# A change to a kernel

A Trainium2 kernel in Tile. Each change is traced through the code before it is run; then its result is given, and at the end why.

## The inputs

From the reference program:

~~~python
kernel_name = 'mk_decoder_postln_d2_seqx_r4_f333b7'
~~~

The reference program's inputs, by name, type and shape:

~~~text
x: float32 [4, 512, 512]
ctx_1024: float32 [4, 512, 256]
fside_BxSx2_0: float32 [4, 512, 2]
L0_attn_Wq: float32 [512, 512]
L0_attn_bq: float32 [512]
L0_attn_Wk: float32 [512, 512]
L0_attn_bk: float32 [512]
L0_attn_Wv: float32 [512, 512]
L0_attn_bv: float32 [512]
L0_attn_Wo: float32 [512, 512]
L0_attn_bo: float32 [512]
L0_xattn_Wq: float32 [128, 256]
L0_xattn_bq: float32 [128]
L0_xattn_Wk: float32 [128, 256]
L0_xattn_bk: float32 [128]
L0_ffn_down_w: float32 [512, 256]
L0_ffn_down_b: float32 [256]
L0_ffn_up_w: float32 [256, 512]
L0_ffn_up_b: float32 [512]
L0_ffn_router_w: float32 [512, 8]
L0_ffn_router_b: float32 [8]
L0_ffn_shared_w1: float32 [256, 256]
L0_ffn_shared_b1: float32 [256]
L0_ffn_shared_w2: float32 [256, 256]
L0_ffn_shared_b2: float32 [256]
L0_ffn_core_w: float32 [512, 512]
L0_ffn_core_b: float32 [512]
L0_ffn_e0_w1: float32 [256, 256]
L0_ffn_e0_b1: float32 [256]
L0_ffn_e0_w2: float32 [256, 256]
L0_ffn_e0_b2: float32 [256]
L0_ffn_e1_w1: float32 [256, 512]
L0_ffn_e1_b1: float32 [512]
L0_ffn_e1_w2: float32 [512, 256]
L0_ffn_e1_b2: float32 [256]
L0_ffn_e2_w1: float32 [256, 768]
L0_ffn_e2_b1: float32 [768]
L0_ffn_e2_w2: float32 [768, 256]
L0_ffn_e2_b2: float32 [256]
L0_ffn_e3_w1: float32 [256, 1024]
L0_ffn_e3_b1: float32 [1024]
L0_ffn_e3_w2: float32 [1024, 256]
L0_ffn_e3_b2: float32 [256]
L0_ffn_e4_w1: float32 [256, 256]
L0_ffn_e4_b1: float32 [256]
L0_ffn_e4_w2: float32 [256, 256]
L0_ffn_e4_b2: float32 [256]
L0_ffn_e5_w1: float32 [256, 512]
L0_ffn_e5_b1: float32 [512]
L0_ffn_e5_w2: float32 [512, 256]
L0_ffn_e5_b2: float32 [256]
L0_ffn_e6_w1: float32 [256, 768]
L0_ffn_e6_b1: float32 [768]
L0_ffn_e6_w2: float32 [768, 256]
L0_ffn_e6_b2: float32 [256]
L0_ffn_e7_w1: float32 [256, 1024]
L0_ffn_e7_b1: float32 [1024]
L0_ffn_e7_w2: float32 [1024, 256]
L0_ffn_e7_b2: float32 [256]
L1_attn_Wqkv: float32 [512, 3072]
L1_attn_Wo: float32 [2048, 512]
L1_xattn_Wq: float32 [512, 512]
L1_xattn_Wkv: float32 [256, 1024]
L1_xattn_Wout: float32 [512, 512]
L1_xattn_bout: float32 [512]
L1_ffn_w_gate: float32 [2048, 512]
L1_ffn_w_up: float32 [2048, 512]
L1_ffn_w_down: float32 [512, 2048]
~~~

## The kernel

This version passes the check below. Parts that the changes do not touch are left out, as marked.

~~~python
from contextlib import ExitStack
import numpy as np
import concourse.bass as bass
import concourse.tile as tile
from concourse import mybir
from concourse._compat import with_exitstack
F32 = mybir.dt.float32
BF16 = mybir.dt.bfloat16
I32 = mybir.dt.int32
AF = mybir.ActivationFunctionType
ALU = mybir.AluOpType
AX = mybir.AxisListType
PSUM = bass.MemoryType.PSUM
P = 128
B, S, F = 4, 512, 512
T = B * S
CTX = 256
L = 256
HID = [256, 512, 768, 1024, 256, 512, 768, 1024]
N_EXP = len(HID)
COST_LAMBDA = 1e-07
H1 = 16
D1 = 128
INNER = 2048
LN_EPS = 1e-05
Q_EPS = 1e-05
MASK_NEG = -2.3819763e38
ROOT_GUESS = float(0x5F3759DF)
ROUND = 12582912.0
TWO_PI_HI = 6.28125
TWO_PI_LO = float(np.float64(2 * np.pi) - 6.28125)
PI_IN = 3.1415925
C_ID, C_COST, C_EVEN, C_ODD, C_FC, C_FS, C_B2W, C_ROW0, C_ROW1, C_BELOW, C_BASE = (
    0, 128, 136, 137, 138, 139, 140, 141, 142, 143, 271)
N_CONST = C_MASK = 279
C_LT = C_MASK + 128
ROOM, BLOCK, MORE = T, 512, 384
B_Q, B_K, B_XQ, B_XK, B_DOWN, B_E1 = 0, 4, 8, 9, 10, 12
N_HCH = sum(HID) // P
N_COLS = B_E1 + N_HCH + L // P
R_BV, R_BO, R_CORE, R_UP, R_OUT = range(5)
# ... lines 42 to 66 left out
    cos, sin = np.cos(ang), np.sin(ang)
# ... lines 68 to 70 left out
def decoder_kernel(ctx: ExitStack, tc: tile.TileContext, a: dict, out: bass.AP):
    nc = tc.nc
    wp = ctx.enter_context(tc.tile_pool(name="weights", bufs=10))
    xp = ctx.enter_context(tc.tile_pool(name="resid", bufs=1))
    cp = ctx.enter_context(tc.tile_pool(name="const", bufs=1))
    ap = ctx.enter_context(tc.tile_pool(name="act", bufs=1))
    tp = ctx.enter_context(tc.tile_pool(name="tmp", bufs=4))
    sp = ctx.enter_context(tc.tile_pool(name="small", bufs=2))
    dp = ctx.enter_context(tc.tile_pool(name="lists", bufs=1, space=bass.MemoryType.DRAM))
    pools, held = {}, ExitStack()
    def open_pools(space_of):
        held.close()
        pools.clear()
        for name, (bufs, space) in space_of.items():
            kind = {"space": PSUM} if space else {}
            pools[name] = held.enter_context(tc.tile_pool(name=name, bufs=bufs, **kind))
    WIDE = {"pp": (1, False), "ps_s": (3, True), "ps_t": (2, True), "ps_m": (3, True)}
    ctx.callback(held.close)
    V, A, G, PE = nc.vector, nc.scalar, nc.gpsimd, nc.tensor
    def act(tag, free, bufs=1, dtype=F32):
        return ap.tile([P, *free], dtype, tag=tag, name=tag, bufs=bufs)
    def tmp(dtype=F32):
        return tp.tile([P, 512], dtype, tag="tmp", name="tmp")
    def small(n, tag, bufs=2):
        return sp.tile([P, n], F32, tag=tag, name=tag, bufs=bufs)
    def prob(tag, free, bufs, dtype=F32):
        return pools["pp"].tile([P, *free], dtype, tag=tag, name=tag, bufs=bufs)
    def pss():
        return pools["ps_s"].tile([P, 512], F32, tag="s", name="ps_s")
    def pst(dtype=F32):
        if "ps_t" not in pools:
            return psm(dtype)
        return pools["ps_t"].tile([P, 512], dtype, tag="t", name="ps_t")
    def psm(dtype=F32):
        return pools["ps_m"].tile([P, 512], dtype, tag="m", name="ps_m")
    def psb():
        return pools["ps_b"].tile([P, 2, 512], F32, tag="b", name="ps_b")
    def weight(free=(2048,), dtype=F32):
        return wp.tile([P, *free], dtype, tag="w", name="w")
    def load(src, free):
        w = weight(free)
        nc.sync.dma_start(w, src)
        return w
    def rows(w):
        return w.rearrange("(k p) n -> p k n", p=P)
    def tk(t):
        return slice(t * P, (t + 1) * P)
    def cols(b):
        return slice(b * S, (b + 1) * S)
    def mm(ps, lhs, rhs):
        n = len(lhs)
        for i, (x, y) in enumerate(zip(lhs, rhs)):
            PE.matmul(ps, lhsT=x, rhs=y, start=(i == 0), stop=(i == n - 1))
    kc = cp.tile([P, N_CONST], F32, tag="kc", name="kc")
    nc.sync.dma_start(kc, a["k_cols"][:, :N_CONST])
    bc = cp.tile([P, N_COLS], F32, tag="bc", name="bc")
    nc.sync.dma_start(bc, a["b_cols"])
    ident = kc[:, C_ID:C_ID + P]
    identb = cp.tile([P, P], BF16, tag="identb", name="identb")
    V.tensor_copy(identb, ident)
    ones = cp.tile([P, P], F32, tag="ones", name="ones")
    G.memset(ones, 1.0)
    def bias_row(i):
        t = ap.tile([P, 512], F32, tag="bias", name="bias", bufs=2)
        nc.sync.dma_start(t, a["b_rows"][i].partition_broadcast(P))
        return t
    def load_xt(b):
        xt = act("xT", [4, S])
        nc.sync.dma_start(xt, rows(a["xT"])[:, :, cols(b)])
        return xt
    xt0 = load_xt(0)
# ... lines 142 to 147 left out
    X = []
    for t in range(T // P):
        x = xp.tile([P, F], F32, tag=f"x{t}", name=f"x{t}")
        nc.sync.dma_start(x, a["x"][tk(t), :])
        X.append(x)
    hidden_of = dp.tile([N_EXP * ROOM, L], F32, tag="hidden", name="hidden")
    result_of = dp.tile([N_EXP * ROOM, L], F32, tag="result", name="result")
    zeros = weight()
    G.memset(zeros, 0.0)
    def clear(i):
        per = N_EXP * ROOM // 16
        for x in (hidden_of, result_of):
            nc.sync.dma_start(x[i * per:(i + 1) * per, :].rearrange("(p r) n -> p (r n)", p=P), zeros)
# ... lines 161 to 164 left out
    def tile_moments(b, i):
        if i == 0:
            moments[b] = small(8, "mv"), small(4, "rstd")
        mv = moments[b][0]
        st = sp.tile([P, 6], F32, tag="bn", name="bn")
        V.bn_stats(st, X[4 * b + i])
        V.bn_aggr(mv[:, 2 * i:2 * i + 2], st)
    def inverse_roots(b, tiles=slice(0, 4)):
        mv, y = moments[b][0], moments[b][1][:, tiles]
        v, t = small(4, "var")[:, tiles], small(4, "newton")[:, tiles]
        G.tensor_scalar(v, mv.rearrange("p (t s) -> p t s", s=2)[:, tiles, 1], LN_EPS, None, ALU.add)
        G.tensor_scalar(y.bitcast(I32), v.bitcast(I32), -0.5, ROOT_GUESS, ALU.mult, ALU.add)
        G.tensor_scalar(v, v, -0.5, None, ALU.mult)
        for _ in range(3):
            G.tensor_tensor(t, v, y, ALU.mult)
            G.tensor_tensor(t, t, y, ALU.mult)
            G.tensor_scalar(t, t, 1.5, None, ALU.add)
            G.tensor_tensor(y, y, t, ALU.mult)
    def normalise_tile(b, i, engine=V):
        mv, rstd = moments[b]
        x = X[4 * b + i]
        engine.tensor_scalar(x, x, mv[:, 2 * i:2 * i + 1], rstd[:, i:i + 1], ALU.subtract, ALU.mult)
    def table_roots(b, tiles=slice(0, 4)):
        mv, rstd = moments[b][0], moments[b][1][:, tiles]
        A.activation(rstd, mv.rearrange("p (t s) -> p t s", s=2)[:, tiles, 1], AF.Sqrt, bias=LN_EPS)
        V.reciprocal(rstd, rstd)
    def layernorm(b):
        for i in range(4):
            tile_moments(b, i)
        table_roots(b)
        for i in range(4):
            normalise_tile(b, i)
    def transposed(b):
        xt = act("xT", [4, S])
        for k in range(4):
            pt = pst()
            for t in range(4):
                PE.transpose(pt[:, tk(t)], X[4 * b + t][:, tk(k)], ident)
            if k % 2:
                V.tensor_copy(xt[:, k, :], pt)
            else:
                A.copy(xt[:, k, :], pt)
        return xt
    def pipelined(heads, first, second):
        held = None
        for h in heads:
            got = first(h)
            if held is not None:
                second(*held)
            held = (h, got)
        second(*held)
    def add_projection(b, lhs, rhs):
        for t in range(4):
            ps = psm()
            mm(ps, [x[:, tk(t)] for x in lhs], rhs)
            V.tensor_tensor(X[4 * b + t], X[4 * b + t], ps, ALU.add)
    def chunks(w):
        return [w[:, k, :] for k in range(w.shape[1])]
    def l0_attn(xt0):
# ... lines 224 to 227 left out
        def half(i):
            return slice(64 * i, 64 * i + 64)
        def prep_values(b):
            for t in range(4):
                G.tensor_tensor(X[4 * b + t], X[4 * b + t], bo, ALU.add)
            v = prob("v", [4, F], 1)
            for t in range(4):
                ps = psm()
                mm(ps, [st["xt"][:, k, tk(t)] for k in range(4)], chunks(w_v))
                V.tensor_tensor(v[:, t, :], ps, bv, ALU.add)
            st["v"] = v
# ... lines 239 to 253 left out
        def scores(n, qi):
# ... lines 255 to 261 left out
            for i in range(2):
                j = slice(2 * qi + i, 2 * qi + i + 1)
                V.tensor_reduce(nmax[:, j], s[i], AX.X, ALU.max, negate=True)
                p = probs[qi, i] = prob("P", [S], 12)
                A.activation(p, s[i], AF.Exp, bias=nmax[:, j], accum_out=sums[:, j])
        def normalise(n, qi):
            probs, sums, _ = soft[n]
            V.reciprocal(sums[:, 2 * qi:2 * qi + 2], sums[:, 2 * qi:2 * qi + 2])
            for i in range(2):
                p = probs[qi, i]
                V.tensor_scalar(p, p, sums[:, 2 * qi + i:2 * qi + i + 1], None, ALU.mult)
        def turn(n, qi, i):
            if (n, i) not in turned:
                turned[n, i] = prob(f"PT{i}", [4, S], 1)
            p, pt = soft[n][0][qi, i], pst()
            for c in range(4):
                PE.transpose(pt[:, tk(c)], p[:, tk(c)], ident)
            dst = turned[n, i][:, :, tk(qi)]
            src = pt.rearrange("p (c q) -> p c q", c=4)
            if i:
                A.copy(dst, src)
            else:
                V.tensor_copy(dst, src)
        def values(n):
            b, m = pairs[n]
            if m == 0:
                st["ft"] = act("attnT", [4, S])
            av = psm()
            for c in range(4):
                for i in range(2):
                    h = 2 * m + i
                    PE.matmul(av[half(i), :], lhsT=st["v"][:, c, 64 * h:64 * h + 64],
                              rhs=turned[n, i][:, c, :], start=(c == 0), stop=(c == 3))
            A.copy(st["ft"][:, m, :], av)
            del turned[n, 0], turned[n, 1], soft[n]
        N = len(pairs)
# ... lines 298 to 306 left out
        for n, (b, m) in enumerate(pairs):
            for step in range(4):
# ... lines 309 to 312 left out
                if n + 2 < N:
                    project(n + 2, step)
                if n + 1 < N and step:
                    normalise(n + 1, step - 1)
            if m == 1 and b + 1 < B:
                st["xt"] = load_xt(b + 1)
            clear(n)
# ... lines 320 to 330 left out
    def l0_xattn(lhs, rhs):
        ctx_of, qk, soft, turned, columns = {}, {}, {}, {}, {}
        def load_ctx(b):
            if b == 0:
                c = [ap.tile([P, S], F32, tag="bias", name="ctx", bufs=2) for _ in range(2)]
            else:
                c = chunks(prob("v", [4, S], 1))[:2]
            for k in range(2):
                nc.sync.dma_start(c[k], rows(a["ctxT"])[:, k, cols(b)])
            ctx_of[b] = c
        def project(b):
            c, ps = ctx_of.pop(b), [pss(), pss()]
            q, k = qk[b] = prob("q", [S], 2), prob("k", [S], 2)
            for i in range(2):
                mm(ps[i], chunks(w_x0[:, i]), c)
            V.tensor_scalar(q, ps[0], bc[:, B_XQ:B_XQ + 1], None, ALU.add)
            A.activation(k, ps[1], AF.Identity, bias=bc[:, B_XK:B_XK + 1])
        def scores(b):
            q, k = qk.pop(b)
            soft[b] = probs, sums = [], small(4, "sums", 3)
            nmax = small(4, "nmax", 3)
            for qi in range(4):
                s = pss()
                PE.matmul(s, lhsT=q[:, tk(qi)], rhs=k, start=True, stop=True)
                V.tensor_reduce(nmax[:, qi:qi + 1], s, AX.X, ALU.max, negate=True)
                probs.append(prob("P", [S], 12))
                A.activation(probs[qi], s, AF.Exp, bias=nmax[:, qi:qi + 1], accum_out=sums[:, qi:qi + 1])
        def normalise(b, qi):
            probs, sums = soft[b]
            V.reciprocal(sums[:, qi:qi + 1], sums[:, qi:qi + 1])
            V.tensor_scalar(probs[qi], probs[qi], sums[:, qi:qi + 1], None, ALU.mult)
        def turn(b):
            probs, dst = soft.pop(b)[0], prob(f"PT{b % 2}", [4, S], 1)
            for c in range(4):
                pt = pst()
                for qi in range(4):
                    PE.transpose(pt[:, tk(qi)], probs[qi][:, tk(c)], ident)
                (A.copy if c % 2 else V.tensor_copy)(dst[:, c, :], pt)
            turned[b] = chunks(dst)
        def turn_residual(b):
            xt = act("attnT" if b % 2 else "xT", [4, S])
            for k in range(4):
                pt = pst()
                for t in range(4):
                    PE.transpose(pt[:, tk(t)], X[4 * b + t][:, tk(k)], ident)
                (V.tensor_copy if k % 2 else A.copy)(xt[:, k, :], pt)
            columns[b] = chunks(xt)
        load_ctx(0)
        load_ctx(1)
        before = None
        with tc.manual_schedule(engines={nc.tensor.engine, nc.vector.engine, nc.scalar.engine}):
            for b in range(-1, B):
                own, left, right = (b, columns.pop(b), turned.pop(b)) if b >= 0 else (B - 1, lhs, rhs)
                more = b + 1 < B
                for t in range(4):
                    ps, x = psm(), X[4 * own + t]
                    mm(ps, [y[:, tk(t)] for y in left], right)
                    if t == 2 and more:
                        for qi in range(4):
                            normalise(b + 1, qi)
                    V.tensor_tensor(x, x, ps, ALU.add)
                    if more:
                        (project, scores, turn_residual, turn)[t](b + 1)
                    if t == 0 and 0 <= b < B - 2:
                        load_ctx(b + 2)
                    tile_moments(own, t)
                    if before is not None:
                        normalise_tile(before, t)
                inverse_roots(own)
# ... lines 400 to 402 left out
    turned = dp.tile([P, 2, S], F32, tag="turned", name="turned")
    def sine(dst, ps, freq, shift):
        x, n = tmp(), tmp()
        V.tensor_scalar(x, ps, freq, shift, ALU.mult, ALU.add)
        V.tensor_scalar(n, x, 1.0 / (2.0 * np.pi), ROUND, ALU.mult, ALU.add)
        V.tensor_scalar(n, n, ROUND, None, ALU.subtract)
        V.scalar_tensor_tensor(x, n, -TWO_PI_HI, x, ALU.mult, ALU.add)
        V.scalar_tensor_tensor(x, n, -TWO_PI_LO, x, ALU.mult, ALU.add)
        V.tensor_scalar(x, x, PI_IN, -PI_IN, ALU.min, ALU.max)
        A.activation(dst, x, AF.Sin)
    def all_angles():
        pos = ap.tile([2 * B, S], F32, tag="bias", name="pos", bufs=2)
        pos_of = tmp()[:2 * B, :P]
        nc.sync.dma_start(pos_of, a["k_pos"])
        for b in range(B):
            nc.sync.dma_start(pos[2 * b:2 * b + 2, :], a["posT"][:, cols(b)])
        ps = psm()
        PE.matmul(ps, lhsT=pos_of, rhs=pos, start=True, stop=True)
        for i, (freq, shift) in enumerate(((C_FC, float(np.pi / 2)), (C_FS, 0.0))):
            x = tmp()
            sine(x, ps, kc[:, freq:freq + 1], shift)
            A.dma_start(turned[:, i, :], x)
    def load_ffn0():
        core = load(rows(a["L0_ffn_core_w"]), (4, F))
        du = weight()
        down = du[:, :1024].rearrange("p (k n) -> p k n", k=4)
        up = du[:, 1024:].rearrange("p (k n) -> p k n", k=2)
        nc.sync.dma_start(down, rows(a["L0_ffn_down_w"]))
        nc.sync.dma_start(up, rows(a["L0_ffn_up_w"]))
        rw = cp.tile([P, 4, N_EXP], F32, tag="rw", name="rw")
        nc.sync.dma_start(rw, rows(a["L0_ffn_router_w"]))
        rb = cp.tile([P, N_EXP], F32, tag="rb", name="rb")
        nc.sync.dma_start(rb, a["L0_ffn_router_b"].partition_broadcast(P))
        return core, down, up, rw, rb
    def load_expert(e):
        name = f"L0_ffn_e{e}" if e < N_EXP else "L0_ffn_shared"
        hid = HID[e] if e < N_EXP else L
        n1, n2 = 2 * hid, hid // P * L
        if n1 + n2 <= 2048:
            w = weight()
            w1, w2 = w[:, :n1], w[:, n1:n1 + n2]
        else:
            w1, w2 = weight()[:, :n1], weight()[:, :n2]
        w1 = w1.rearrange("p (k n) -> p k n", k=2)
        w2 = w2.rearrange("p (k n) -> p k n", n=L)
        nc.sync.dma_start(w1, rows(a[name + "_w1"]))
        nc.sync.dma_start(w2, rows(a[name + "_w2"]))
        return w1, w2
# ... lines 451 to 456 left out
    def l0_ffn():
        slots = [cp.tile([P, T // P], I32, tag=f"slot{k}", name="slot") for k in range(2)]
        share = [cp.tile([P, T // P], F32, tag=f"share{k}", name="share") for k in range(2)]
        run = cp.tile([P, N_EXP], F32, tag="run", name="run")
        counts = cp.tile([P, 12], I32, tag="counts", name="counts")
        cub, ub = bias_row(R_CORE), bias_row(R_UP)
        tables = prob("ctx", [2, S], 1).rearrange("p k n -> p (k n)")
        b_down, lower = tables[:, :L], tables[:, L:L + 64].rearrange("p (e j) -> p e j", e=8)
        nc.sync.dma_start(tables[:, L:L + 64], a["k_cols"][:, C_LT:C_LT + 64])
        diag, ps = tmp(), psm()
        for m in range(2):
            V.tensor_scalar(diag[:, tk(m)], ident, bc[:, B_DOWN + m:B_DOWN + m + 1], None, ALU.mult)
        PE.matmul(ps[:, :L], lhsT=ones, rhs=diag[:, :L], start=True, stop=True)
        V.tensor_copy(b_down, ps[:, :L])
        G.tensor_tensor(cub, cub, ub, ALU.add)
        G.memset(run, 0.0)
        b1g = cp.tile([P, N_HCH + 31], F32, tag="b1g", name="b1g")
# ... lines 474 to 478 left out
        def t48(m):
            return sp.tile([P, 4, N_EXP], F32, tag=f"t48_{m}", name="t48", bufs=1)
        def along(x):
            return x.unsqueeze(2).to_broadcast([P, 4, N_EXP])
        def rows_of(i):
            return gh[i // 8][:, L * (i % 8):L * (i % 8) + L]
        def hidden(b):
            xt = st["xt"] = transposed(b)
            for t in (0, 2):
# ... lines 488 to 494 left out
                A.activation(g, g, AF.Gelu)
            gx = st["gx", b] = prob("v", [4, S], 1) if b == 2 else act("attnT", [4, S])
            A.activation(gx, xt, AF.Gelu)
        def logits(b):
# ... lines 499 to 505 left out
            mx, sm = small(4, "mx", 1), small(4, "sm", 1)
            V.tensor_reduce(mx, lg, AX.X, ALU.max)
            V.tensor_tensor(lg, lg, along(mx), ALU.subtract)
            A.activation(lg, lg, AF.Exp)
# ... lines 510 to 512 left out
            V.tensor_tensor(p, lg, along(sm), ALU.mult)
            above, ties = (tmp()[:, :256].rearrange("p (t e j) -> p t e j", t=4, e=8) for _ in range(2))
            pj = p.unsqueeze(2).to_broadcast([P, 4, 8, 8])
            pe = p.unsqueeze(3).to_broadcast([P, 4, 8, 8])
# ... lines 517 to 542 left out
        def send(b):
# ... lines 544 to 561 left out
            if b == B - 1:
# ... lines 563 to 566 left out
                most = small(4, "most", 1)
                V.tensor_reduce(most, pairs, AX.X, ALU.max)
                V.tensor_copy(each[:, :, 0], most)
                V.tensor_copy(each[:, :, 1:3], pairs)
        def core(b):
            add_projection(b, chunks(st.pop(("gx", b))), chunks(core_w))
        def products(e, n, x, sink):
            w1, w2 = experts[e]
            nj = w2.shape[1]
            def first(j):
                c = base[e] + j
                ps = psm()
                mm(ps[:, :n], [w1[:, k, tk(j)] for k in range(2)], x)
                h, hg = prob("q", [S], 3), prob("k", [S], 3)
                A.activation(h[:, :n], ps[:, :n], AF.Gelu, bias=bc[:, c:c + 1])
                if e < N_EXP:
                    V.tensor_scalar(hg[:, :n], h[:, :n], b1g[:, c - B_E1:c - B_E1 + 1], None, ALU.subtract)
                else:
                    V.tensor_scalar(hg, h, 0.1, None, ALU.mult)
                return hg
            def second(j, hg):
                if j == 0:
                    now["o"] = [pss(), pss()]
                if e < N_EXP:
                    for t in range(n // P):
                        last = t % 2 == 1 or t == n // P - 1
                        PE.matmul(now["o"][t // 2][:, L * (t % 2):L * (t % 2) + L], lhsT=hg[:, tk(t)],
                                  rhs=w2[:, j, :], start=(j == 0 and t % 2 == 0), stop=(j == nj - 1 and last))
                else:
                    for m in range(2):
                        PE.matmul(now["o"][m], lhsT=w2[:, j, tk(m)], rhs=hg, start=(j == 0), stop=(j == nj - 1))
                if j == nj - 1:
                    sink(now["o"])
            return [(lambda j=j: first(j), lambda hg, j=j: second(j, hg)) for j in range(nj)]
        def flush():
            if "piece" in now:
                second, got = now.pop("piece")
                second(got)
        def run_pieces(pieces, between=()):
            between = dict(between)
            for i, (first, second) in enumerate(pieces):
                got = first()
                if i in between:
                    between[i]()
                flush()
                now["piece"] = second, got
        def shared_expert(b):
            x = [prob("PT", [S], 6) for _ in range(2)]
            for m in range(2):
                pt = pst()
                for t in range(4):
                    PE.transpose(pt[:, tk(t)], rows_of(4 * b + t)[:, tk(m)], ident)
                V.tensor_copy(x[m], pt)
            def sink(o):
                A.copy(shared[0][:, cols(b)], o[0])
                V.tensor_copy(shared[1][:, cols(b)], o[1])
            run_pieces(products(N_EXP, S, x, sink))
            flush()
        def fetch(e, start, n, got=None):
            got = got if got is not None else prob("ctx", [n // P, L], 1)
            at = e * ROOM + start
            d = nc.sync.dma_start(got, hidden_of[at:at + n, :].rearrange("(u p) n -> p u n", p=P)).ins
            for s in scatters:
                tc.add_manual_dep(d, s.name, mybir.DependencyInfo(
                    mybir.DependencyClass.Sync, mybir.DependencyReason.DATA), reason="rows of the list")
            return got
        def turn(got, n, x=None):
            x = x or [prob("PT", [S], 6) for _ in range(2)]
            for m in range(2):
                pt = pst()
                for t in range(n // P):
                    PE.transpose(pt[:, tk(t)], got[:, t, tk(m)], ident)
                if m:
                    V.tensor_copy(x[m][:, :n], pt[:, :n])
                else:
                    A.copy(x[m][:, :n], pt[:, :n])
            return x
        def store(e, start, n):
            def sink(o):
                for i in range((n // P + 1) // 2):
                    u = min(2, n // P - 2 * i)
                    r, w = prob("P", [S], 8), L * u
                    if i:
                        V.tensor_copy(r[:, :w], o[i][:, :w])
                    else:
                        A.copy(r[:, :w], o[i][:, :w])
                    at = e * ROOM + start + 2 * i * P
                    nc.sync.dma_start(result_of[at:at + u * P, :].rearrange("(u p) n -> p u n", p=P),
                                      r[:, :w].rearrange("p (u n) -> p u n", u=u))
            return sink
        def block(e, start, n, x, between=()):
            run_pieces(products(e, n, [y[:, :n] for y in x], store(e, start, n)), between)
        def add_every(e):
            w2 = experts[e][1]
            ps, at, nj = pst(), base[e] - B_E1, w2.shape[1]
            for i in range(nj):
                r = slice(32 * (i % 4), 32 * (i % 4) + 32)
                PE.matmul(ps[r, :L], lhsT=b1g[:, at + i:at + i + 32], rhs=w2[:, i, :],
                          start=(i < 4), stop=(i + 4 >= nj))
            n = 32 * min(nj, 4)
            V.tensor_tensor(every[:n], every[:n], ps[:n, :L], ALU.add)
        hidden(0)
        logits(0)
        core(0)
        hidden(1)
        send(0)
        logits(1)
        hidden(2)
        send(1)
        logits(2)
        core(1)
        shared_expert(0)
        hidden(3)
        send(2)
        logits(3)
        shared_expert(1)
        send(3)
        shared_expert(2)
        b2 = ap.tile([N_EXP + 1, L], F32, tag="bias", name="b2", bufs=2)
        nc.sync.dma_start(b2, a["b2_rows"])
        every = prob("cos", [S], 1)[:, :L]
        V.memset(every, 0.0)
        ps = pst()
        PE.matmul(ps[:1, :L], lhsT=kc[:N_EXP + 1, C_B2W:C_B2W + 1], rhs=b2, start=True, stop=True)
        V.tensor_copy(every[:1], ps[:1, :L])
        all_angles()
        experts.update((e, load_expert(e)) for e in range(1, 3))
        got = {0: fetch(0, 0, BLOCK), 1: fetch(1, 0, BLOCK, act("xT", [BLOCK // P, L]))}
        experts[3] = load_expert(3)
        shared_expert(3)
        add_every(0)
        add_every(1)
        def add_bias():
            for x in X:
                G.tensor_tensor(x, x, cub, ALU.add)
        turned = {}
        def turn_next(e):
            if e < N_EXP:
                turned[e] = turn(got.pop(e), BLOCK)
                following = max(e + 1, 2)
                if following < N_EXP and following not in got:
                    got[following] = fetch(following, 0, BLOCK)
        turn_next(0)
        add_bias()
        for e in range(N_EXP):
            block(e, 0, BLOCK, turned.pop(e), {1: lambda: turn_next(e + 1)})
            if 0 < e < N_EXP - 1:
                add_every(e + 1)
            if e % 2 == 0:
                continue
            flush()
            rest = act("xT", [2, MORE // P, L])
            more = [fetch(e - 1 + i, BLOCK, MORE, rest[:, i]) for i in range(2)]
            most, *count = nc.values_load_multi_w_load_instructions(counts[0:1, 3 * (e // 2):3 * (e // 2) + 3])[1]
            with tc.If(most > BLOCK):
                for i in range(2):
                    with tc.If(count[i] > BLOCK):
                        x = turn(more[i], MORE)
                        block(e - 1 + i, BLOCK, MORE, x)
                        flush()
                        with tc.If(count[i] > BLOCK + MORE):
                            for start in range(BLOCK + MORE, ROOM, MORE):
                                n = min(MORE, ROOM - start)
                                block(e - 1 + i, start, n, turn(fetch(e - 1 + i, start, n, rest[:, i]), n, x))
                                flush()
            experts.update((i, load_expert(i)) for i in range(e + 3, min(e + 5, N_EXP)))
        everyT = cp.tile([P, 2], F32, tag="everyT", name="everyT")
        for m in range(2):
            ps = pst()
            PE.matmul(ps[:, :1], lhsT=every[:, tk(m)], rhs=kc[:, C_ROW1:C_ROW1 + 1], start=True, stop=True)
            V.tensor_copy(everyT[:, m:m + 1], ps[:, :1])
        results = {}
        for b in range(B):
            y = results[b] = weight((4, 2, L))
            for t in range(4):
                for k in range(2):
                    G.indirect_dma_start(out=y[:, t, k, :], out_offset=None, in_=result_of[:],
                                         in_offset=bass.IndirectOffsetOnAxis(
                                             ap=slots[k][:, 4 * b + t:4 * b + t + 1], axis=0))
        in_order.enter_context(tc.manual_schedule(engines={nc.tensor.engine, nc.vector.engine, nc.scalar.engine}))
        core(2)
        def finish(b):
            y, o = results.pop(b), prob("ctx", [2, S], 1)
            for t in range(4):
                g1, g2 = (x[:, 4 * b + t:4 * b + t + 1] for x in share)
                A.activation(y[:, t, 0, :], y[:, t, 0, :], AF.Copy, scale=g1)
                V.scalar_tensor_tensor(y[:, t, 0, :], y[:, t, 1, :], g2, y[:, t, 0, :], ALU.mult, ALU.add)
            for m in range(2):
                pt = pst()
                for t in range(4):
                    PE.transpose(pt[:, tk(t)], y[:, t, 0, tk(m)], ident)
                V.scalar_tensor_tensor(o[:, m, :], pt, everyT[:, m:m + 1], shared[m][:, cols(b)],
                                       ALU.add, ALU.add)
            add_projection(b, chunks(o), chunks(up_w))
            layernorm(b)
            if b == 0:
                core(3)
# ... lines 764 to 767 left out
    def l1_attn(at_start, at_end):
        cos, sin = prob("cos", [S], 1), prob("sin", [S], 1)
# ... lines 770 to 777 left out
        for of, g in ((wq, 0), (wq, 1), (wo, 0), (wq, 2), (wo, 1), (wq, 3), (wo, 2), (wo, 3)):
            src = wqkv[:, :, g * F:(g + 1) * F] if of is wq else rows(a["L1_attn_Wo"])[:, 4 * g:4 * g + 4, :]
            of[g] = load(src, (4, F))
        def rope(dst, ps, scale):
            x, y = tmp(), tmp()
            V.scalar_tensor_tensor(x, ps, scale, cos, ALU.mult, ALU.mult)
            V.scalar_tensor_tensor(y[0:64], ps[64:128], scale, sin[64:128], ALU.mult, ALU.mult)
            V.scalar_tensor_tensor(y[64:128], ps[0:64], scale, sin[0:64], ALU.mult, ALU.mult)
            G.tensor_tensor(dst, x, y, ALU.add)
        heads = [(b, h) for b in range(B) for h in range(H1)]
        st, qs, ks, ps_q, ps_sm = {}, {}, {}, {}, {}
        def prep_values(b):
            v = prob("v", [4, F], 1)
            for t in range(4):
                ps = psm()
                mm(ps, [st["xt"][:, k, tk(t)] for k in range(4)], chunks(wv))
                A.copy(v[:, t, :], ps)
            st["v"] = v
        def keys(n):
            b, h = heads[n]
            if h % 4 == 0:
                ps = psm()
                mm(ps, [wk[:, k, tk(h // 4)] for k in range(4)], chunks(st["xt"]))
                ks[b, h // 4] = prob("k", [S], 3)
                rope(ks[b, h // 4], ps, 1.0)
        def queries(n, i):
            b, h = heads[n]
            if i == 0:
                ps_q[n] = psm()
            PE.matmul(ps_q[n], lhsT=wq[h // 4][:, i, tk(h % 4)], rhs=st["xt"][:, i, :],
                      start=(i == 0), stop=(i == 3))
            if i == 3:
                qs[n] = prob("q", [S], 3)
                rope(qs[n], ps_q.pop(n), float(D1) ** -0.5)
        def scores(n, qi):
# ... lines 813 to 819 left out
            V.tensor_tensor(s[:, tk(qi)], s[:, tk(qi)], causal_mask, ALU.add)
            V.tensor_reduce(nmax[:, qi:qi + 1], s[:, :w], AX.X, ALU.max, negate=True)
            p = probs[qi] = prob("P", [S], 8)
            A.activation(p[:, :w], s[:, :w], AF.Exp, bias=nmax[:, qi:qi + 1],
                         accum_out=sums[:, qi:qi + 1])
        def normalise(n, qi):
            probs, sums, _ = ps_sm[n]
            p, w = probs[qi], (qi + 1) * P
            V.reciprocal(sums[:, qi:qi + 1], sums[:, qi:qi + 1])
            V.tensor_scalar(p[:, :w], p[:, :w], sums[:, qi:qi + 1], None, ALU.mult)
        def turn(n, c):
            probs = ps_sm[n][0]
            pt = pst()
            for qi in range(c, 4):
                PE.transpose(pt[:, tk(qi)], probs[qi][:, tk(c)], ident)
            sb = prob("PT", [S], 6)
            if c % 2:
                V.tensor_copy(sb[:, c * P:], pt[:, c * P:])
            else:
                A.copy(sb[:, c * P:], pt[:, c * P:])
            return sb
        def values(n, pts):
# ... lines 842 to 849 left out
            if h % 4 == 0:
                st["ft"] = act("attnT", [4, S])
            A.copy(st["ft"][:, h % 4, :], av)
            if h % 4 == 3:
# ... lines 854 to 859 left out
        def turn_residual(b, k):
            if k == 0:
                st["xt"] = act("xT", [4, S])
            pt = pst()
            for t in range(4):
                PE.transpose(pt[:, tk(t)], X[4 * b + t][:, tk(k)], ident)
            if k % 2:
                V.tensor_copy(st["xt"][:, k, :], pt)
            else:
                A.copy(st["xt"][:, k, :], pt)
        N = len(heads)
# ... lines 871 to 884 left out
        for n, (b, h) in enumerate(heads):
# ... lines 886 to 888 left out
            for i in range(4):
# ... lines 890 to 892 left out
                if i == 0:
                    next(rest, None)
                if h == 13 and b + 1 < B and i >= 2:
                    turn_residual(b + 1, 2 * i - 4)
                    turn_residual(b + 1, 2 * i - 3)
                if n + 2 + i // 2 < N:
                    queries(n + 2 + i // 2, (i + 2) % 4)
                pts.append(turn(n, i))
                if n + 1 < N and i:
                    normalise(n + 1, qi + 1)
            rest = values(n, pts)
# ... lines 904 to 913 left out
    EARLY, MIDDLE, LATE = range(3)
    def quantized(plan, name, n, sums_at, scale_at, rounds_at):
        src = rows(a[name])
        per = 2048 // n
        got = {}
        def chunk(c):
            got["w"] = load(src[:, per * c:per * (c + 1), :], (per, n))
        def half(w, i):
            return w.rearrange("p k n -> p (k n)")[:, 1024 * i:1024 * i + 1024]
        def add_up(c, i):
            if c == 0 and i == 0:
                got["part"] = small(8, "part", 1)
            V.tensor_reduce(got["part"][:, 2 * c + i:2 * c + i + 1], half(got["w"], i), AX.X, ALU.add,
                            apply_absolute_value=True)
        def row_sums():
            got["row"] = small(1, "row", 1)
            V.tensor_reduce(got["row"], got["part"], AX.X, ALU.add)
        def scale_of():
            ps = pst()
            PE.matmul(ps[:, :1], lhsT=ones, rhs=got["row"], start=True, stop=True)
            scale = cp.tile([P, 1], F32, tag=f"ws_{name}", name="ws")
            V.tensor_scalar(scale, ps[:, :1], 1.0 / (F * INNER), Q_EPS, ALU.mult, ALU.add)
            got["inv"] = cp.tile([P, 1], F32, tag=f"wi_{name}", name="wi")
            V.reciprocal(got["inv"], scale)
            wq = got["wq"] = [weight((2 * per, n), BF16) for _ in range(2)]
            quant[name] = chunks(wq[0]) + chunks(wq[1]), scale
        def round_off(c, i):
            w = half(got["w"], i)
            dst = half(got["wq"][c // 2][:, per * (c % 2):per * (c % 2 + 1), :], i)
            V.tensor_scalar(w, w, got["inv"], ROUND, ALU.mult, ALU.add)
            G.tensor_scalar(w, w, ROUND + 1.0, ROUND - 1.0, ALU.min, ALU.max)
            got[c, i] = dst, w
        def narrow(c, i):
            dst, w = got.pop((c, i))
            A.activation(dst, w, AF.Copy, bias=-ROUND)
        for c in range(4):
            for at, f in ((sums_at, add_up), (rounds_at, round_off)):
                plan(at + 4 * c - 2 + (c == 0 and at == sums_at), LATE, chunk, c)
                for i in range(2):
                    plan(at + 4 * c + 2 * i, LATE, f, c, i)
# ... lines 954 to 959 left out
    def scale_of_row(s):
        inv = small(1, "one", 8)
        V.tensor_scalar(s, s, 1.0 / 127.0, Q_EPS, ALU.mult, ALU.add)
        V.reciprocal(inv, s)
        return inv
    def largest(t):
        s = small(1, "one", 8)
        V.tensor_reduce(s, X[t], AX.X, ALU.max, apply_absolute_value=True)
        rounded[t] = s, scale_of_row(s)
    def divide(t, x):
        G.tensor_scalar(x, X[t], rounded[t][1], ROUND, ALU.mult, ALU.add)
    def turn_rounded(t, x, xq, xqt):
        A.activation(xq, x, AF.Copy, bias=-ROUND)
        nc.sync.dma_start_transpose(xqt, xq)
        rounded[t] = rounded[t][0], xqt
    def l1_xattn():
# ... lines 976 to 979 left out
        def strip(i):
            return slice(32 * i, 32 * i + 32)
        def load_batch(b):
            own = weight((4, S))
            nc.sync.dma_start(own[:, 0:2, :], rows(a["ctxT"])[:, :, cols(b)])
            for i in range(8):
                nc.sync.dma_start(own[16 * i:16 * i + 16, 2:4, :], turned[32 * b:32 * b + 16])
            st["ctx"], st["next"] = own[:, 0:2, :], own
        def angles():
            st["rope"] = st["next"][:, 2, :], st["next"][:, 3, :]
        def turn_residual(b, k):
            if k == 0:
                st["xt"] = act("xT", [4, S])
            pt = psm()
            for t in range(4):
                PE.transpose(pt[:, tk(t)], X[4 * b + t][:, tk(k)], ident)
            A.copy(st["xt"][:, k, :], pt)
            if k == 3:
                for t in range(4):
                    G.tensor_tensor(X[4 * b + t], X[4 * b + t], st["bout"], ALU.add)
        def prep_values(b, t):
            c, ps = st["ctx"], psm()
            mm(ps, [c[:, k, tk(t)] for k in range(2)], [st["wkv"][:, k, F:] for k in range(2)])
            A.copy(vv[t].rearrange("p j (u c) -> p j u c", c=16)[:, :, 0:3:2, :],
                   ps.rearrange("p (j u c) -> p j u c", u=2, c=16))
        def project_queries(M, half, part):
# ... lines 1006 to 1013 left out
            if half == 0:
                kept["xq"] = tmp()
            A.activation(kept["xq"][:, n], ps, AF.Copy, scale=0.25)
            if half == 1:
                swap("q")
        def project_keys(M, k):
            if k == 0:
                kept["ps"] = psm()
            PE.matmul(kept["ps"], lhsT=st["wkv"][:, k, tk(M % 4)], rhs=st["ctx"][:, k, :],
                      start=(k == 0), stop=(k == 1))
            if k == 1:
                kept["xk"] = tmp()
                A.copy(kept["xk"], kept["ps"])
                swap("k")
        def swap(what):
            x, y = kept["x" + what], tmp()
            for u in range(2):
                G.dma_start(y[u:P:2, :], x[1 - u:P:2, :])
            kept["y" + what] = y
        def rotate(what):
            cos, sin = st["rope"]
            x, y = kept.pop("x" + what), kept.pop("y" + what)
            G.tensor_tensor(x, x, cos, ALU.mult)
            G.tensor_tensor(y, y, sin, ALU.mult)
            kept[what] = prob(f"{what}x", [S], 1) if "ps_b" in pools else tmp()
            G.tensor_tensor(kept[what], x, y, ALU.add)
        def queries(M, par):
            q = qk["q", 2 * M + par] = prob(f"q{par}", [S], 2)
            A.activation(q, kept["q"], AF.Copy, scale=mask[par])
        def keys(M, par):
            k = qk["k", 2 * M + par] = prob(f"k{par}", [S], 2)
            V.tensor_scalar(k, kept["k"], mask[par], one_row[par], ALU.mult, ALU.add)
        def first_pass(g, qi, half, s):
            q, k = qk["q", g], qk["k", g]
            for j in range(2):
                i = 2 * half + j
                PE.matmul(s[:, j, :], lhsT=q[strip(i), tk(qi)], rhs=k[strip(i), :], start=True, stop=True)
        def row_maxes(g, qi, half, s):
            at = maxes[g % 2][:, qi, :].rearrange("p (i c) -> p i c", c=32)
            V.tensor_reduce(at[:, 2 * half:2 * half + 2, 16 * (1 - g % 2)], s, AX.X, ALU.max, negate=True)
        def turn_maxes(g):
            pt, q = psm(), qk["q", g]
            for qi in range(4):
                PE.transpose(pt[:, tk(qi)], maxes[g % 2][:, qi, :], ident)
            V.tensor_tensor(q, q, pt, ALU.add)
        def second_pass(g, c, half, s):
            q, k = qk["q", g], qk["k", g]
            for j in range(2):
                i = 2 * half + j
                PE.matmul(s[:, j, :], lhsT=k[strip(i), tk(c)], rhs=q[strip(i), :], start=True, stop=True)
        def exponentials(g, c, half, s):
            p = pts[g, c, half] = prob("PT2", [2, S], 4)
            A.activation(p, s, AF.Exp)
        def values(g, c):
            m, par = (g // 2) % 4, g % 2
            if c == 0:
                avs[g] = psm()
            for i in range(4):
                PE.matmul(avs[g][strip(i), :], lhsT=vv[c][:, 4 * m + i, 16 * par:16 * par + 32],
                          rhs=pts[g, c, i // 2][:, i % 2, :], start=(c == 0), stop=(c == 3))
        def gather(g):
            av = avs.pop(g)
            if g % 2 == 0:
                f, s = prob("feat", [S], 1), prob("sum", [S], 1)
                A.activation(f, av, AF.Copy, scale=even)
                A.activation(s, av, AF.Copy, scale=odd)
                fs[g // 2] = f, s
                return
            f, s = fs[g // 2]
            V.scalar_tensor_tensor(s, av, even, s, ALU.mult, ALU.add)
            V.scalar_tensor_tensor(f, av, odd, f, ALU.mult, ALU.add)
        def invert_sums(M):
            pt = psm()
            for qi in range(4):
                PE.transpose(pt[:, tk(qi)], fs[M][1][:, tk(qi)], ident)
            inv = small(32, "inv").rearrange("p (q i u) -> p q i u", q=4, u=2)
            of = pt.rearrange("p (q i u c) -> p q i u c", q=4, u=2, c=16)
            for u in range(2):
                V.reciprocal(inv[:, :, :, u], of[:, :, :, 1 - u, 0])
            kept["each"] = tmp()
            A.copy(kept["each"].rearrange("p (n c) -> p n c", c=16),
                   inv.rearrange("p q i u -> p (q i u)").unsqueeze(2).to_broadcast([P, 32, 16]))
        def normalise(M):
            b, m, ps = M // 4, M % 4, psm()
            for qi in range(4):
                PE.transpose(ps[:, tk(qi)], kept["each"][:, tk(qi)], ident)
            if m == 0:
                fts[b] = [ap.tile([P, S], F32, tag="bias", name="ft", bufs=2)] if b % 2 else []
                fts[b] += chunks(act("attnT_odd", [3, S]) if b % 2 else act("attnT", [4, S]))
            V.tensor_tensor(fts[b][m], fs.pop(M)[0], ps, ALU.mult)
        def out_projection(b, t, half, part):
# ... lines 1105 to 1119 left out
        def plan(step, place, f, *args):
            todo.setdefault((step, place), []).append((f, args))
# ... lines 1122 to 1162 left out
        def first_rows(t, part):
            if t == 0 and part == 0:
                st["rows"] = act("xT", [4, S])
            x, xq = st["rows"][:, t, :], st["rows"][:, 2 + t, :].bitcast(BF16)
            if part == 0:
                largest(t)
            elif part == 1:
                divide(t, x)
            else:
                turn_rounded(t, x, xq[:, 0:F], xq[:, F:2 * F].rearrange("p (k n) -> p k n", k=4))
# ... lines 1173 to 1195 left out
        def run():
# ... lines 1197 to 1204 left out
            N = 32 * B
            with tc.manual_schedule(engines={nc.tensor.engine, nc.vector.engine, nc.scalar.engine}):
                for step in range(min(x for x, _ in todo), max(x for x, _ in todo) + 1):
                    ahead, now, past = step + 5, step, step - 1
                    for half in range(2):
# ... lines 1210 to 1233 left out
    def l1_ffn():
# ... lines 1235 to 1240 left out
        N = T // P
        hidden, turned, scales, ps_d = {}, {}, {}, {}
        def scales_of(t):
            scales[t] = small(4, "sums", 3)[:, 0:2]
            G.tensor_scalar(scales[t], both, rounded[t][0], None, ALU.mult)
        def gate_and_up(t, n):
            if n == 0:
                hidden[t] = [prob("h", [2, 512], 4) for _ in range(2)], small(4, "nmax", 3)[:, 0:2]
            pg, pu, g = pss(), psm(), prob("silu", [512], 3)
            nn, xs = slice(512 * n, 512 * n + 512), chunks(rounded[t][1])
            mm(pg, xs, [w[:, nn] for w in wg])
            mm(pu, xs, [w[:, nn] for w in wu])
            A.activation(g, pg, AF.Silu, scale=scales[t][:, 0:1])
            V.scalar_tensor_tensor(hidden[t][0][n // 2][:, n % 2, :], pu, scales[t][:, 1:2], g,
                                   ALU.mult, ALU.mult)
        def flat(x):
            return x.rearrange("p k n -> p (k n)")
        def largest_of(t, i):
            h, part = hidden[t]
            V.tensor_reduce(part[:, i:i + 1], flat(h[i]), AX.X, ALU.max, apply_absolute_value=True)
        def divide_hidden(t):
            h, part = hidden[t]
            s, ds = small(1, "one", 8), small(1, "one", 8)
            V.tensor_reduce(s, part, AX.X, ALU.max)
            inv = scale_of_row(s)
            for i, engine in enumerate((V, G if t < N - 1 else V)):
                engine.tensor_scalar(flat(h[i]), flat(h[i]), inv, ROUND, ALU.mult, ALU.add)
            G.tensor_tensor(ds, s, sd, ALU.mult)
            hidden[t] = h, ds
        def turn_hidden(t, i):
            hq, hqt = prob("hq", [1024], 3, BF16), prob("hqt", [8, P], 6, BF16)
            A.activation(hq, flat(hidden[t][0][i]), AF.Copy, bias=-ROUND)
            nc.sync.dma_start_transpose(hqt, hq)
            turned.setdefault(t, []).extend(chunks(hqt))
        def down(t):
            ps_d[t] = pst()
            mm(ps_d[t], turned.pop(t), wd)
        def add_down(t):
            V.scalar_tensor_tensor(X[t], ps_d.pop(t), hidden.pop(t)[1], X[t], ALU.mult, ALU.add)
            tile_moments(t // 4, t % 4)
            (inverse_roots if t < N - 2 else table_roots)(t // 4, slice(t % 4, t % 4 + 1))
        def store(t):
            mv, rstd = (x[:, t % 4 * n:] for x, n in zip(moments[t // 4], (2, 1)))
            if t == N - 1:
                normalise_tile(t // 4, t % 4)
            else:
                shift = small(1, "one", 8)
                G.tensor_scalar(shift, mv[:, 0:1], rstd[:, 0:1], -1.0, ALU.mult, ALU.mult)
                A.activation(X[t], X[t], AF.Identity, scale=rstd[:, 0:1], bias=shift)
            nc.sync.dma_start(out[tk(t), :], X[t])
# ... lines 1291 to 1328 left out
def _layout(inp):
    f = {k: np.asarray(v) for k, v in inp.items()}
    d = {"x": f["x"].reshape(T, F)}
    d["xT"] = d["x"].T
    d["ctxT"] = f["ctx_1024"].reshape(T, CTX).T
    d["posT"] = f["fside_BxSx2_0"].reshape(T, 2).T
# ... lines 1335 to 1354 left out
def build(arrays):
    import concourse.bacc as bacc
    nc = bacc.Bacc("TRN2", target_bir_lowering=False, num_devices=1)
    args = {k: nc.dram_tensor(f"in_{k}", v.shape, mybir.dt.from_np(v.dtype), kind="ExternalInput").ap()
            for k, v in arrays.items()}
    out = nc.dram_tensor("out_0", (T, F), F32, kind="ExternalOutput").ap()
    with tile.TileContext(nc) as tc:
        decoder_kernel(tc, args, out)
    return nc
def kernel(**inputs):
    from concourse.bass_utils import run_bass_kernel_spmd
    arrays = _layout(inputs)
    nc = build(arrays)
    r = run_bass_kernel_spmd(nc, [{f"in_{k}": v for k, v in arrays.items()}], core_ids=[0])
    return r.results[0]["out_0"].reshape(B, S, F)
~~~

## The check

Each version is built for the chip and then run in the instruction-level simulator with its race detector on. The run must end, and the outputs must be finite and agree with the reference within bounds. A version can fail by a data race, a semaphore race, a deadlock, NaN or inf, wrong values, a read of memory that it has not written, or a refusal by the build. The simulator fills memory that was never written with NaN and refuses most reads of bytes that still belong to an earlier tile. Tile gives a tile its slot at its first write; tiles of one tag take their slots in the order in which the code first writes them, while other ready work may be reordered; a deadlock over slots is found when the kernel is built.

## Change 1, to the kernel above

~~~diff
--- before.py
+++ after.py
@@ -622,20 +622,24 @@
                 V.tensor_copy(shared[1][:, cols(b)], o[1])
             run_pieces(products(N_EXP, S, x, sink))
             flush()
-        def fetch(e, start, n, got=None):
-            got = got if got is not None else prob("ctx", [n // P, L], 1)
+        def fetch(e, start, n, got):
             at = e * ROOM + start
             d = nc.sync.dma_start(got, hidden_of[at:at + n, :].rearrange("(u p) n -> p u n", p=P)).ins
             for s in scatters:
                 tc.add_manual_dep(d, s.name, mybir.DependencyInfo(
                     mybir.DependencyClass.Sync, mybir.DependencyReason.DATA), reason="rows of the list")
-            return got
+            return [got[:, u, :] for u in range(n // P)]
+        def fetch_block(e):
+            if e % 2 == 0:
+                return fetch(e, 0, BLOCK, prob("ctx", [BLOCK // P, L], 1))
+            halves = [prob("P", [S], 8).rearrange("p (u n) -> p u n", u=2) for _ in range(2)]
+            return [x for i in range(2) for x in fetch(e, 2 * P * i, 2 * P, halves[i])]
         def turn(got, n, x=None):
             x = x or [prob("PT", [S], 6) for _ in range(2)]
             for m in range(2):
                 pt = pst()
                 for t in range(n // P):
-                    PE.transpose(pt[:, tk(t)], got[:, t, tk(m)], ident)
+                    PE.transpose(pt[:, tk(t)], got[t][:, tk(m)], ident)
                 if m:
                     V.tensor_copy(x[m][:, :n], pt[:, :n])
                 else:
@@ -691,7 +695,7 @@
         V.tensor_copy(every[:1], ps[:1, :L])
         all_angles()
         experts.update((e, load_expert(e)) for e in range(1, 3))
-        got = {0: fetch(0, 0, BLOCK), 1: fetch(1, 0, BLOCK, act("xT", [BLOCK // P, L]))}
+        got = {e: fetch_block(e) for e in range(2)}
         experts[3] = load_expert(3)
         shared_expert(3)
         add_every(0)
@@ -703,9 +707,8 @@
         def turn_next(e):
             if e < N_EXP:
                 turned[e] = turn(got.pop(e), BLOCK)
-                following = max(e + 1, 2)
-                if following < N_EXP and following not in got:
-                    got[following] = fetch(following, 0, BLOCK)
+                if e + 2 < N_EXP:
+                    got[e + 2] = fetch_block(e + 2)
         turn_next(0)
         add_bias()
         for e in range(N_EXP):
~~~

### Trace

1. The hunks in order.
 - Hunk 1a: `fetch` loses its default destination and now returns `[got[:, u, :] for u in range(n // P)]`, a Python list of [128, 256] views, instead of the tile.
 - Hunk 1b: new `fetch_block(e)`. An even expert fetches into tag "ctx" (1 buffer, [128, 4, 256]). An odd expert fetches into two tiles of tag "P" (8 buffers, [128, 512]) viewed as [128, 2, 256], by two DMAs.
 - Hunk 1c: `turn` indexes `got[t][:, tk(m)]` instead of `got[:, t, tk(m)]`.
 - Hunk 2: `got` starts as `{e: fetch_block(e) for e in range(2)}`; expert 1 leaves tag "xT" for tag "P".
 - Hunk 3: `turn_next(e)` prefetches `e + 2` where it fetched `max(e + 1, 2)`.

2. Every caller of `fetch` must now pass a destination and accept a list. The callers are `fetch_block` (both arms), `more = [fetch(e - 1 + i, BLOCK, MORE, rest[:, i]) ...]`, and `turn(fetch(e - 1 + i, start, n, rest[:, i]), n, x)`. All pass `got`. `rest[:, i]` is [128, 3, 256]. The innermost loop has start = 896, 1280, 1664 with 2048 - 1664 = 384, so n is always 384 and the destination always has three units. All results go to `turn`, which reads `got[0..2]` or `got[0..3]`. No consumer indexes the list as a tile.

3. Do the odd halves cover the right rows? `fetch(e, 2 * P * i, 2 * P, halves[i])` gives at = 2048e + 0 and 2048e + 256, n = 256. The source "(u p) n -> p u n" with p = 128 gives [128, 2, 256]. The destination is 512 floats split with u = 2, so n = 256 = L. The shapes match. For e = 1 the addresses are 2048..2303 and 2304..2559. The comprehension yields half 0 unit 0, half 0 unit 1, half 1 unit 0, half 1 unit 1, that is rows 0, 128, 256, 384, the order of the old `got[:, t, :]`. The transpose input is [128, 128] FP32 in SBUF with `ident`, as before, into `pt[:, tk(t)]`. The numbers are unchanged.

4. Is each fetch ordered after the scatters? The manual dependency loop sits inside `fetch` and runs for each of the two DMAs, with class Sync. `scatters` is filled in the unseen part of `send`; `send(3)` is called before `got = {e: ...}`, so the call position is unchanged. The Trainium skill's page on DMA says two DMAs on one queue are not ordered by the queue and that only the completion semaphore orders them; the Sync edge supplies that wait on both halves. The two halves write different tiles, so they need no order between them.

5. Does the prefetch reach every expert exactly once, before its pop? Start: 0, 1. `turn_next(0)`: pop 0, fetch 2. In block 0, `turn_next(1)`: pop 1, fetch 3. In block 1, `turn_next(2)`: pop 2, fetch 4. In block 4, `turn_next(5)`: pop 5, fetch 7. In block 5, `turn_next(6)`: 8 is not below 8, no fetch. In block 6, `turn_next(7)` pops 7. `turn_next(8)` does nothing. The smallest expert has hid 256, nj = 2, so the key 1 in `between` is reached in every block. Every key exists when popped.

6. Tag "ctx" has one buffer. Its order of writes: `tables`, fetch 0, fetch 2, fetch 4, fetch 6, then `finish`'s `o`. Each fetch of e + 2 is emitted after `turn` of e, the last reader of its predecessor. Fetch 0 follows `tables` as before. Expert 1's old destination, and the old fetches of 3, 5 and 7, drop out of this chain. Closed.

7. Tag "xT": the removed use was expert 1's block; the next is `rest` at e = 1, first written by the `more` fetches. Its predecessor becomes `st["xt"]` of `hidden(3)`. Could a reader of that tile lie after `rest`? Readers printed are `A.activation(gx, xt, AF.Gelu)` in `hidden`; `logits` is partly left out, but `logits(3)` is called before the old expert 1 fetch, which already required that tile to be released. Later release only helps.

8. Tag "P", 8 slots, is the new load. Who else writes it inside `l0_ffn`? Printed: `store`, two tiles per block of 512 (`r, w = prob("P", [S], 8), L * u`, i = 0 and 1), and two per block of 384 (u = 2, then 1). Element type and size match the new tiles exactly, and the requested count is the same 8, so no space is added. Earlier-phase tiles of that tag (12 requested in `l0_xattn`) end before this phase; where the pool is reopened lies in left-out lines.

9. Trace of first writes: fetch 1 takes two slots. Block 0, i = 1: `first` for piece 1, then `turn_next(1)` reads expert 1's halves and fetch 3 takes two slots (4 at most). `flush` runs piece 0's second. Block 0's sink runs in block 1's first `flush`, taking two slots drained by SP DMAs into `result_of`. Fetch 3 needs only free slots and the scatters; it does not depend on block 0's store. So first-write order fetch 3, store 0 contains no cycle. Middle: fetch 5 is emitted in block 2 after `turn` of 3, ahead of store 2. Last: fetch 7 in block 4, read in block 6. At most two odd blocks overlap while the older is being released: 4 of 8 slots.

10. Is there a cycle across the conditional blocks? At e = 1 expert 3's two tiles are live from block 0 until `turn_next(3)` in block 2, across the whole `tc.If`. Inside, per i, blocks at 512, 896, 1280, 1664 write 4 × 2 = 8 tiles, 16 in all. If slots went strictly round robin, one of these tiles would wait for a slot whose reader comes after the If, a deadlock. Is assignment round robin? Slots come from a free pool, released when all accessors finish. The code confirms it: tag "w" has 10 slots, and `core_w` and `up_w`, loaded once, are read in `core(2)` and `finish` after the experts (1 gives one tile, 2 gives two, 3 two, 4 and 5 one each, 6 and 7 two each: 11 tiles) pass through that tag. A ring of 10 would already block there. So the If rotates through the other six slots, each freed by its own store DMA.

11. Are the live halves safe if the If is skipped? They are written before it and read after it, outside it in both cases. `turned[e + 1]` in "PT" already lives the same way. The If's own tiles are written and read within it. No conditional first write feeds an unconditional read.

12. Could the SP queue block itself? Fetch 3 waits on scatters (GpSimd) and a slot; with two slots in use there are six others. Stores queued after it wait on ACT and DVE copies fed by TensorE, none of which need fetch 3 before block 2's `turn_next(3)`. At e = 5, fetch 7 is already emitted in block 4. No wait points backwards.

13. Weighing: shapes, row order, prefetch coverage and scatter edges all close. The riskiest new access is expert 3's pair of "P" tiles held across the first If while 16 store tiles pass through the tag; free-pool assignment, shown by tag "w", closes it. The residual doubt is the unseen use of "P" in `hidden`, `logits` or `send`. The forecast is a pass; a slot deadlock would be the likeliest failure otherwise.

Verdict before the run: it passes the check (chance of passing: 85 in 100).

### Result

The version deadlocked.

~~~text
DeadlockException: Deadlock detected!
Tile cos_7279 (needed by I-7283, InstDMACopy from kernel.py::775) is waiting for a slot of tag 'cos' (without tag= or offset=, a tile's tag is its name) of pool 'pp' (bufs=1); all of that tag's slots are held by cos_3964.
Tile xT_4856 (needed by I-4857, InstDMACopy from kernel.py::627) is waiting for a slot of tag 'xT' (without tag= or offset=, a tile's tag is its name) of pool 'act' (bufs=1); all of that tag's slots are held by xT_4219.
Tile w_4632 (needed by I-4633, InstDMACopy from kernel.py::448) is waiting for a slot of tag 'w' (without tag= or offset=, a tile's tag is its name) of pool 'weights' (bufs=10); all of that tag's slots are held by w_2487, w_2489, w_2499, w_3214, w_3215, w_4000, w_4003, w_4004, w_4013, w_4014.
Tile ctx_4768 (needed by I-4769, InstDMACopy from kernel.py::627) is waiting for a slot of tag 'ctx' (without tag= or offset=, a tile's tag is its name) of pool 'pp' (bufs=1); all of that tag's slots are held by ctx_4171.
Tile P_4269 (needed by I-4233, BassTileConditionalBlock from kernel.py::724) is waiting for a slot of tag 'P' (without tag= or offset=, a tile's tag is its name) of pool 'pp' (bufs=8); only 2 of that tag's slots are held (by P_4123, P_4124), but this control-flow block can't start until as many are free as its body uses.
If the tiles on a line above must be live at the same time, raise bufs= for their tag or give some of them another tag.
  line 1370, in kernel: nc = build(arrays)
  line 1364, in build: with tile.TileContext(nc) as tc:
~~~

## Trying a fix

The line for `P_4269` says that a conditional block cannot start: tag "P" has 8 slots, only `P_4123` and `P_4124` are held, but its body needs more than the other six. Each `i` under `tc.If(most > BLOCK)` stores four blocks of 384 rows, two "P" tiles each, 16 in all, so the body likely claims all 8. The two held are very likely expert 3's halves: `got[e + 2] = fetch_block(e + 2)` in `turn_next(1)` writes them in block 0, and only `turn_next(3)` in block 2, behind the If, reads them. Step 10 wrongly let six slots serve. The "xT", "w", "ctx" and "cos" lines appear to follow from the blocked If. No "P" tile may stay live across the If. Fetching odd experts behind it supplies that without new space; experts 5 and 7 have the same slip.

~~~diff
--- before.py
+++ after.py
@@ -708,5 +708,5 @@
             if e < N_EXP:
                 turned[e] = turn(got.pop(e), BLOCK)
-                if e + 2 < N_EXP:
+                if e % 2 == 0 and e + 2 < N_EXP:
                     got[e + 2] = fetch_block(e + 2)
         turn_next(0)
@@ -733,4 +733,6 @@
                                 block(e - 1 + i, start, n, turn(fetch(e - 1 + i, start, n, rest[:, i]), n, x))
                                 flush()
+            if e + 2 < N_EXP:
+                got[e + 2] = fetch_block(e + 2)
             experts.update((i, load_expert(i)) for i in range(e + 3, min(e + 5, N_EXP)))
         everyT = cp.tile([P, 2], F32, tag="everyT", name="everyT")
~~~

Experts 3, 5 and 7 are now fetched after the Ifs of e = 1, 3 and 5 and turned in blocks 2, 4 and 6, before the next If. Earlier stores release their "P" tiles without the If, so all 8 slots can come free. First-write order keeps the later halves behind the body's tiles. Even fetches still cross an If in "ctx", which its body never writes. No space is added. The risk is a second shortage hidden by the first; a pass is likely. Chance of passing: 90 in 100.

The patched version passed the check.

The pass bears out that the build gets through once no odd expert's halves stay live across an `If`. How it counts the body's demand stays inferred, and the patched version was not run on a chip. The patch cures the fault and keeps both tags. It gives up part of the prefetch: the fetches of experts 3, 5 and 7 no longer overlap the blocks and the `If` before them. They are even emitted later than in the kernel before the change, where `turn_next(e + 1)` fetched expert `e + 2` inside block `e`, ahead of the `If`. Of the even fetches, only those of experts 4 and 6 cross an `If`; expert 2 is turned in block 1, before the first one.

## Why change 1 failed

The deciding rule is one of entry: the scheduler treats an `If` as one discrete unit, which starts only when as many slots of a tag are free as its body still has to take, counting no more than `bufs` for the body. Slots that the body could recycle inside do not count as free at its start.

Before the change, the prefetch that crossed the block lay in `ctx`, which the body does not write, so `P` held nothing across it.

On a chip. The build stops while the instructions are being ordered, so no program exists and nothing reaches a chip.

The trace in hindsight. Step 10 found the right place and the right totals, two tiles held and 16 written, then closed with "the If rotates through the other six slots, each freed by its own store DMA". It tested only round-robin against a free pool, and assumed that the six free slots were enough for the block to start. Tile schedules an `If` as one discrete unit, which should have raised the question of slots at its entry.

Step 11's parallel, "already lives the same way", was not counted: `PT` has six slots, two held by `turned[2]`, and the body takes two per expert, four in all, which just fits. `P` has eight, with two held against a body that writes 16.

Step 9's "4 of 8 slots" left out the block's demand. Step 12's "No wait points backwards" is false too: the block waits on tiles read after it. Step 13 repeats step 10's error where it says that free-pool assignment "closes it". Step 6 has a slip that played no part: it lets expert 1's old destination drop out of the `ctx` chain, but that destination lay in `xT`, as step 7 says.

To carry over. When a tile, such as a prefetch, is written before a `tc.If` block and read after it, and the body also writes its tag, add the held slots to the body's tiles of that tag, counting no more than `bufs` for the body, and compare with `bufs`: the same body with its sixteen tiles starts in eight slots when none is held across it, but slots that it could recycle did not help it start here.
